# Folding W1·W2 into one query weight, spreading the key and query projections over neighbouring phases, and re-pacing the ScalarE copy-outs

A Trainium2 kernel in raw Bass, reviewed for correctness before it was run.

## The reference

~~~python
import numpy as np
import jax
import jax.numpy as jnp
def _softmax(x, axis=-1):
    return jax.nn.softmax(x, axis=axis)
def _gelu(x):
    return jax.nn.gelu(x, approximate=True)
def _silu(x):
    return jax.nn.silu(x)
def _sigmoid(x):
    return jax.nn.sigmoid(x)
def _layernorm(x, axis=-1, eps=1e-05):
    m = jnp.mean(x, axis=axis, keepdims=True)
    v = jnp.var(x, axis=axis, keepdims=True)
    return (x - m) / jnp.sqrt(v + eps)
def _scatter_add(tgt, idx, src, axis=0):
    return tgt.at[idx].add(src)
def _segment_sum(src, seg, n):
    return jax.ops.segment_sum(src, seg, n)
kernel_name = 'mk_adj_preln_d2_adj_r2_6ecf9d'
def setup_inputs(seed: int=0):
    np.random.seed(seed)
    _w = jnp.asarray
    def _rec_inputs():
        import jax
        import jax.numpy as jnp
        _gk = jax.random.key(seed)
        x = -0.0005207 + 1.001 * jax.random.normal(jax.random.fold_in(_gk, 1), (1354, 256), jnp.float32)
        _w = (1.0 + jnp.arange(1354, dtype=jnp.float32)) ** (-0.5)
        _w = _w / _w.mean()
        _pij = jnp.clip(0.0014771 * _w[:, None] * _w[None, :], 0.0, 1.0)
        _a = jax.random.uniform(jax.random.fold_in(_gk, 2), (1354, 1354)) < _pij
        _a = jnp.logical_or(_a, jnp.eye(1354, dtype=bool))
        _af = _a.astype(jnp.float32)
        _af = _af * jax.random.uniform(jax.random.fold_in(_gk, 3), (1354, 1354), jnp.float32, 0.05, 1)
        adj = _af
        return (x, adj)
    x, adj = _rec_inputs()
    def _L0_gnn_setup():
        import jax, jax.numpy as jnp
        import numpy as np
        N, D_IN, D_ATTN, STEPS, P_NUC, TAU = (2048, 256, 64, 2, 0.9, 1.0)
        LN_EPS = 1e-05
        def _xavier(key, shape):
            fan_in, fan_out = (shape[-2], shape[-1])
            lim = np.sqrt(6.0 / (fan_in + fan_out))
            return jax.random.uniform(key, shape, jnp.float32, -lim, lim)
        def _adj_from_feats(Xa, W1, W2, W3):
            Q = Xa @ W1
            K = Xa @ W3
            logits = Q @ W2 @ K.T / TAU
            idx = jnp.argsort(-logits, axis=1)
            vals = jnp.take_along_axis(logits, idx, axis=1)
            csum = jnp.cumsum(jax.nn.softmax(vals, axis=1), axis=1)
            k_i = jnp.sum(csum < P_NUC, axis=1) + 1
            ranks = jnp.arange(logits.shape[1])[None, :]
            keep_sorted = ranks < k_i[:, None]
            inv = jnp.argsort(idx, axis=1)
            keep = jnp.take_along_axis(keep_sorted, inv, axis=1)
            masked = jnp.where(keep, logits, -jnp.inf)
            return jax.nn.softmax(masked, axis=1)
        key = jax.random.key(seed)
        ks = jax.random.split(key, 9)
        return {'X': jax.random.normal(ks[0], (N, D_IN), jnp.float32), 'S': jax.random.uniform(ks[1], (N, N), jnp.float32), 'W1': _xavier(ks[2], (D_IN, D_ATTN)), 'W2': _xavier(ks[3], (D_ATTN, D_ATTN)), 'W3': _xavier(ks[4], (D_IN, D_ATTN)), 'U1': _xavier(ks[5], (STEPS, D_IN, D_IN)), 'U2': _xavier(ks[6], (STEPS, D_IN, D_IN)), 'U3': _xavier(ks[7], (STEPS, D_IN, D_IN)), 'gamma': jnp.ones((D_IN,), jnp.float32), 'beta': jnp.zeros((D_IN,), jnp.float32)}
    _L0_gnn_all = _L0_gnn_setup()
    _L0_gnn_in = {k: v for k, v in _L0_gnn_all.items() if k in ('W1', 'W2', 'W3', 'U1', 'U2', 'U3', 'gamma', 'beta')}
    del _L0_gnn_all
    def _L1_gnn_setup():
        import jax, jax.numpy as jnp
        import numpy as np
        N = 4096
        D_IN = 256
        D_OUT = 256
        NEG_BIG = -9000000000000000.0
        key = jax.random.key(seed)
        kx, ka, kw, kb, kn, ke = jax.random.split(key, 6)
        x = jax.random.normal(kx, (N, D_IN), dtype=jnp.float32)
        adj = (jax.random.uniform(ka, (N, N)) > 0.9).astype(jnp.float32)
        stdv = 1.0 / np.sqrt(D_OUT)
        weight = jax.random.uniform(kw, (D_IN, D_OUT), minval=-stdv, maxval=stdv, dtype=jnp.float32)
        bias = jax.random.uniform(kb, (D_OUT,), minval=-stdv, maxval=stdv, dtype=jnp.float32)
        node_w = jax.random.uniform(kn, (D_IN, 1), minval=-1.0, maxval=1.0, dtype=jnp.float32)
        stdv_e = 1.0 / np.sqrt(D_IN)
        edge_w = jax.random.uniform(ke, (D_IN, D_IN), minval=-stdv_e, maxval=stdv_e, dtype=jnp.float32)
        return {'x': x, 'adj': adj, 'weight': weight, 'bias': bias, 'node_w': node_w, 'edge_w': edge_w}
    _L1_gnn_all = _L1_gnn_setup()
    _L1_gnn_in = {k: v for k, v in _L1_gnn_all.items() if k in ('weight', 'bias', 'node_w', 'edge_w')}
    del _L1_gnn_all
    return {'x': x, 'adj': adj, 'L0_gnn_W1': _L0_gnn_in['W1'], 'L0_gnn_W2': _L0_gnn_in['W2'], 'L0_gnn_W3': _L0_gnn_in['W3'], 'L0_gnn_U1': _L0_gnn_in['U1'], 'L0_gnn_U2': _L0_gnn_in['U2'], 'L0_gnn_U3': _L0_gnn_in['U3'], 'L0_gnn_gamma': _L0_gnn_in['gamma'], 'L0_gnn_beta': _L0_gnn_in['beta'], 'L1_gnn_weight': _L1_gnn_in['weight'], 'L1_gnn_bias': _L1_gnn_in['bias'], 'L1_gnn_node_w': _L1_gnn_in['node_w'], 'L1_gnn_edge_w': _L1_gnn_in['edge_w']}
def reference(x, adj, L0_gnn_W1, L0_gnn_W2, L0_gnn_W3, L0_gnn_U1, L0_gnn_U2, L0_gnn_U3, L0_gnn_gamma, L0_gnn_beta, L1_gnn_weight, L1_gnn_bias, L1_gnn_node_w, L1_gnn_edge_w):
    import jax
    import jax.numpy as jnp
    def _L0_gnn_ref(X, S, W1, W2, W3, U1, U2, U3, gamma, beta):
        import jax, jax.numpy as jnp
        import numpy as np
        N, D_IN, D_ATTN, STEPS, P_NUC, TAU = (2048, 256, 64, 2, 0.9, 1.0)
        LN_EPS = 1e-05
        def _xavier(key, shape):
            fan_in, fan_out = (shape[-2], shape[-1])
            lim = np.sqrt(6.0 / (fan_in + fan_out))
            return jax.random.uniform(key, shape, jnp.float32, -lim, lim)
        def _adj_from_feats(Xa, W1, W2, W3):
            Q = Xa @ W1
            K = Xa @ W3
            logits = Q @ W2 @ K.T / TAU
            idx = jnp.argsort(-logits, axis=1)
            vals = jnp.take_along_axis(logits, idx, axis=1)
            csum = jnp.cumsum(jax.nn.softmax(vals, axis=1), axis=1)
            k_i = jnp.sum(csum < P_NUC, axis=1) + 1
            ranks = jnp.arange(logits.shape[1])[None, :]
            keep_sorted = ranks < k_i[:, None]
            inv = jnp.argsort(idx, axis=1)
            keep = jnp.take_along_axis(keep_sorted, inv, axis=1)
            masked = jnp.where(keep, logits, -jnp.inf)
            return jax.nn.softmax(masked, axis=1)
        n = X.shape[0]
        S = S + jnp.eye(n, dtype=X.dtype)
        Rf = S / jnp.clip(S.sum(axis=1, keepdims=True), 1e-12)
        Rb = S / jnp.clip(S.sum(axis=0), 1e-12)[:, None]
        Xf, Xb, Xa = (X, X, X)
        Z = jnp.zeros_like(X)
        for s in range(STEPS):
            A = _adj_from_feats(Xa, W1, W2, W3)
            Xf = Rf @ Xf
            Xb = Rb @ Xb
            Xa = A @ Xa
            Z = Z + (Xf @ U1[s] + Xb @ U2[s] + Xa @ U3[s])
        Y = X + Z
        mu = Y.mean(axis=-1, keepdims=True)
        var = Y.var(axis=-1, keepdims=True)
        return (Y - mu) / jnp.sqrt(var + LN_EPS) * gamma + beta
    def _L1_gnn_ref(x, adj, weight, bias, node_w, edge_w):
        import jax, jax.numpy as jnp
        import numpy as np
        N = 4096
        D_IN = 256
        D_OUT = 256
        NEG_BIG = -9000000000000000.0
        node_att = jax.nn.softmax(x @ node_w, axis=0)
        h = x @ edge_w
        e = h @ h.T
        e = jnp.where(adj > 0, e, NEG_BIG)
        edge_att = jax.nn.softmax(e, axis=1)
        combined_att = node_att * edge_att
        support = x @ weight
        output = adj * combined_att @ support
        return output + bias
    h = jnp.maximum(_layernorm(x, axis=-1), 0.0)
    x = x + _L0_gnn_ref(h, adj, L0_gnn_W1, L0_gnn_W2, L0_gnn_W3, L0_gnn_U1, L0_gnn_U2, L0_gnn_U3, L0_gnn_gamma, L0_gnn_beta)
    h = jnp.maximum(_layernorm(x, axis=-1), 0.0)
    x = x + _L1_gnn_ref(h, adj, L1_gnn_weight, L1_gnn_bias, L1_gnn_node_w, L1_gnn_edge_w)
    return x
_drawn_inputs = setup_inputs
def setup_inputs(seed=0):
    import zlib
    import numpy as np
    out = dict(_drawn_inputs(seed))
    spreads = {'L0_gnn_gamma': (1.0, 0.2), 'L0_gnn_beta': (0.0, 0.1)}
    factors = {'L1_gnn_weight': 8.0, 'L1_gnn_bias': 2.719, 'L1_gnn_node_w': 8.0}
    for name, (base, spread) in spreads.items():
        noise = np.random.default_rng([zlib.crc32(name.encode()), seed]).standard_normal(out[name].shape)
        drawn = base * np.exp(spread * noise) if base else spread * noise
        out[name] = jnp.asarray(drawn.astype(out[name].dtype))
    for name, factor in factors.items():
        out[name] = (out[name] * factor).astype(out[name].dtype)
    return out
~~~

## The kernel before

This version passed the check below.

Parts that the change does not touch are left out, as marked.

~~~python
from contextlib import ExitStack
import concourse.bass as bass
from concourse import mybir
F32 = mybir.dt.float32
BF16 = mybir.dt.bfloat16
I32 = mybir.dt.int32
ALU = mybir.AluOpType
ACT = mybir.ActivationFunctionType
AX = mybir.AxisListType
P = 128
P_NUC = 0.9
LN_EPS = 1e-5
NEG_BIG = -9.0e15
HUGE = 1.0e30
HALVINGS = (6, 9)
def gnn_block(nc, x, adj, adj_t, W1, W2, W3, U1, U2, U3, gamma, beta, weight, bias, node_w, edge_w, out):
    N, D = x.shape
    H = W1.shape[1]
    NT = -(-N // P)
    FULL = N // P
    TAIL = N - FULL * P
    DC = D // P
    BANK = 512
    NB = -(-N // BANK)
    TB = BANK // P
    PAD = 8
    assert DC == 2 and N % 2 == 0 and NT == FULL + 1 and TAIL > 0 and NB == 3 and H <= P and 2 * D == BANK
    SHARED = (3, 4)
    OWN = (NT - SHARED[0], NT - SHARED[1])
    LATE = 3
    FIRST = range(0, (NB - 1) * TB)
    REST = range((NB - 1) * TB, NT)
    LOWEST = (1.0 - P_NUC) / N * 0.999
    MAX_ROUNDS = float(-(-N // 8))
    def rows(t):
        return P if t < FULL else TAIL
    def nodes(t):
        return slice(t * P, t * P + rows(t))
    def bank_of(b):
        return slice(b * BANK, min(N, (b + 1) * BANK))
    def bank_len(b):
        return min(N, (b + 1) * BANK) - b * BANK
    with ExitStack() as ctx:
        def sb(name, shape, dt=F32):
            return ctx.enter_context(nc.sbuf_tensor(name, shape, dt))
        def sem(name):
            return ctx.enter_context(nc.semaphore(name))
# ... lines 48 to 54 left out
        reg_u = sb("reg_u", [P, 2, DC, 2, D])
        below = sb("below", [P, N + PAD])
        ST = reg_adj
        E = reg_rows
        h = reg_h[:, :, 0:D]
        hT = reg_t
        XaT = reg_t
        Z = reg_z[:, :].rearrange("p (t d) -> p t d", t=NT)
        FB = reg_mix[:, :].rearrange("p (t d) -> p t d", t=NT)
        h2T = reg_mix[:, 0:DC * N].rearrange("p (c n) -> p c n", c=DC)
        hhT = reg_mix[:, NT * D:NT * D + DC * N].rearrange("p (c n) -> p c n", c=DC)
        AT = reg_at[:, :, :].rearrange("p b (j r) -> p b j r", j=NT)
        Q2T = reg_at[:, 0, 0:N]
        KT = reg_at[:, 1, 0:N]
        QT = below[:, 0:N]
        GT = reg_at[:, 0, 0:2 * D].rearrange("p (b d) -> p b d", b=2)
        share = reg_at[:, 1, 0:4 * D].rearrange("p (b d) -> p b d", b=2)
        unused = reg_at[:, 0, 2 * D:2 * D + N // 2].bitcast(BF16)
        late_share = reg_t[:, 0, 0:4 * D].rearrange("p (b d) -> p b d", b=2)
        dropped = [half[:, i * N:(i + 1) * N] for half in (below[:, 0:N].bitcast(BF16), reg_t[:, 0, :].bitcast(BF16),
                                                           reg_t[:, 1, :].bitcast(BF16)) for i in range(2)]
        U12 = reg_u
        xa = reg_u[:, 0, 0, :, :]
        h2 = xa
        spare = reg_rows[:, 0:5, :].rearrange("p t n -> p (t n)")
        xres = spare[:, 0:NT * D].rearrange("p (t d) -> p t d", t=NT)
        o = NT * D
        gam, bet, bia = (spare[:, o + i * D:o + (i + 1) * D] for i in range(3))
        o += 3 * D
        EW = spare[:, o:o + DC * D].rearrange("p (c d) -> p c d", c=DC)
        o += DC * D
        WN = spare[:, o:o + DC * (D + 1)].rearrange("p (c d) -> p c d", c=DC)
# ... lines 87 to 110 left out
        rounds_i = sb("rounds_i", [NT, 1], I32)
        top = sb("top", [P, 8])
        taken = sb("taken", [P, 8])
        zero8 = sb("zero8", [P, 8])
        cum = sb("cum", [P, 9])
        ps = ctx.enter_context(nc.psum_tensor("ps", [P, 8, BANK], F32))
        x_in, w_in, u_in, st_in, sp_in, adj_in, out_done = (
            sem(n) for n in ("x_in", "w_in", "u_in", "st_in", "sp_in", "adj_in", "out_done"))
        st_diag, const_ready = sem("st_diag"), sem("const_ready")
        w_zero = sem("w_zero")
        var_ready, sd_ready, norm_ready = sem("var_ready"), sem("sd_ready"), sem("norm_ready")
        h_ready, h_turned, hT_ready = sem("h_ready"), sem("h_turned"), sem("hT_ready")
        qk_done, q_copied, k_copied, q2_copied = (sem(n) for n in ("qk_done", "q_copied", "k_copied", "q2_copied"))
        logits_done, max_ready, exp_done = sem("logits_done"), sem("max_ready"), sem("exp_done")
        factor_ready, mid_ready, shared_mass = sem("factor_ready"), sem("mid_ready"), sem("shared_mass")
        sx_done, sx_ready, csum_done, inv_ready = sem("sx_done"), sem("sx_ready"), sem("csum_done"), sem("inv_ready")
        g_turned, gT_ready, gu_done, gu_ready = sem("g_turned"), sem("gT_ready"), sem("gu_done"), sem("gu_ready")
        x3_done, x3_ready, sv_done, sv_ready = sem("x3_done"), sem("x3_ready"), sem("sv_done"), sem("sv_ready")
        share_added = sem("share_added")
        need_ready, need_turned = sem("need_ready"), sem("need_turned")
        A_ready, A_turned, AT_ready, kept_ready = sem("A_ready"), sem("A_turned"), sem("AT_ready"), sem("kept_ready")
        ax_done, xa_ready, xa_turned, xaT_ready = sem("ax_done"), sem("xa_ready"), sem("xa_turned"), sem("xaT_ready")
        y_ready = sem("y_ready")
        xbeta_ready, yn_ready, x1_ready, h2_ready, xb_ready = (
            sem(n) for n in ("xbeta_ready", "yn_ready", "x1_ready", "h2_ready", "xb_ready"))
        h2_turned, h2T_ready, hh_done, hhT_ready = sem("h2_turned"), sem("h2T_ready"), sem("hh_done"), sem("hhT_ready")
        sup_done, sup_ready = sem("sup_done"), sem("sup_ready")
        negm_ready, e_done, em_ready, p_ready, pa_ready = (
            sem(n) for n in ("negm_ready", "e_done", "em_ready", "p_ready", "pa_ready"))
        pa_turned, paT_ready, out_sum, out_ready = (
            sem(n) for n in ("pa_turned", "paT_ready", "out_sum", "out_ready"))
        score_max, score_turned, score_top, score_spread, score_all, score_exp, score_sum, score_tot, natt_ready = (
            sem(n) for n in ("score_max", "score_turned", "score_top", "score_spread", "score_all", "score_exp",
# ... lines 144 to 148 left out
        def bank_at(i):
            return (6 + i) % 8
        def columns(tiles):
            return slice(tiles[0], tiles[-1] + 1)
        HH = ([(m, b) for b in range(NB - 1) for m in range(DC)], [(m, NB - 1) for m in range(DC)])
        HH_BANKS = (5, 3, 4, 5, 5, 3)
# ... lines 155 to 162 left out
        def _(sp):
            sp.dma_start(E[:, 0:FULL, 0:D], x[0:FULL * P, :].rearrange("(t p) d -> p t d", p=P)).then_inc(x_in, 16)
            sp.dma_start(E[0:TAIL, FULL, 0:D], x[FULL * P:N, :]).then_inc(x_in, 16)
            sp.dma_start(W1s[:, :, 0:H], W1.rearrange("(c p) n -> p c n", p=P)).then_inc(w_in, 16)
            sp.dma_start(W3s[:, :, 0:H], W3.rearrange("(c p) n -> p c n", p=P)).then_inc(w_in, 16)
            sp.wait_ge(w_zero, 1)
            sp.dma_start(W2s[0:H, 0:H], W2).then_inc(w_in, 16)
            for k in range(NT):
                sp.dma_start(ST[0:rows(k), k, :], adj_t[nodes(k), :]).then_inc(st_in, 16)
            for s in range(2):
                for dst, U in ((U12[:, 0, :, s, :], U1), (U12[:, 1, :, s, :], U2), (U3s[:, :, s, :], U3)):
                    sp.dma_start(dst, U[s, :, :].rearrange("(c p) n -> p c n", p=P)).then_inc(u_in, 16)
            sp.wait_ge(sv_done, NT)
            for t in range(NT):
                sp.dma_start(adj_n[0:rows(t), t, :], adj[nodes(t), :]).then_inc(adj_in, 16)
            sp.wait_ge(A_turned, NB * (NT + 5))
            sp.dma_start(xres[:, 0:FULL, :], x[0:FULL * P, :].rearrange("(t p) d -> p t d", p=P)).then_inc(sp_in, 16)
            sp.dma_start(xres[0:TAIL, FULL, :], x[FULL * P:N, :]).then_inc(sp_in, 16)
            for dst, src in ((gam, gamma), (bet, beta), (bia, bias)):
                sp.dma_start(dst, src.partition_broadcast(P)).then_inc(sp_in, 16)
            sp.dma_start(EW, edge_w.rearrange("(c p) n -> p c n", p=P)).then_inc(sp_in, 16)
            sp.dma_start(WN[:, :, 0:D], weight.rearrange("(c p) n -> p c n", p=P)).then_inc(sp_in, 16)
# ... lines 185 to 191 left out
        def _(pool):
            G = nc.gpsimd
            G.memset(W2s[:, :], 0.0).then_inc(w_zero, 1)
            if H < P:
                G.memset(W1s[:, :, H:P], 0.0)
# ... lines 197 to 228 left out
            pool.wait_ge(adj_in, 16 * NT)
            pool.wait_ge(A_turned, NB * (NT + 7))
            for t in range(2):
                absent(t)
# ... lines 233 to 246 left out
        def _(act):
            A = nc.scalar
            def copy(dst, src):
                return A.activation(dst, src, ACT.Copy)
            def scaled(dst, src, by):
                return A.activation(dst, src, ACT.Copy, scale=by)
            def roots(n, tiles):
                act.wait_ge(var_ready, n + 1)
                A.activation(sd[:, columns(tiles)], var[:, columns(tiles)], ACT.Sqrt).then_inc(sd_ready, 1)
            def norms(n, tiles):
                roots(n, tiles)
                act.wait_ge(norm_ready, n + 1)
# ... lines 259 to 262 left out
            def h2T_out(t):
                act.wait_ge(h2_turned, t + 1)
                copy(h2T[:, :, nodes(t)], turned_features(3 + t % 2, 0, rows(t))).then_inc(h2T_ready, 1)
            def second_norms(n, tiles):
                roots(n, tiles)
                act.wait_ge(norm_ready, n + 1)
                for t in tiles:
                    r = rows(t)
                    if t >= 2:
                        act.wait_ge(h2_turned, t - 1)
                    A.activation(h2[0:r, t % 2, :], Z[0:r, t, :], ACT.Relu, bias=nmr[0:r, t:t + 1],
                                 scale=rstd[0:r, t:t + 1]).then_inc(h2_ready, 1)
                    if t > tiles[0]:
                        h2T_out(t - 1)
                h2T_out(tiles[-1])
            def hh_out(group):
                first = len(HH[0]) * group
                for i, (m, b) in enumerate(HH[group], start=first):
                    act.wait_ge(hh_done, i + 1)
                    copy(hhT[:, m, bank_of(b)], ps[:, HH_BANKS[i], 0:bank_len(b)]).then_inc(hhT_ready, 1)
            def sup_out(tiles):
                for t in tiles:
                    r = rows(t)
                    act.wait_ge(sup_done, t + 1)
                    copy(support[0:r, t, :], ps[0:r, sup_bank(t), 0:D + 1]).then_inc(sup_ready, 1)
            def projections(s):
                for done, dst, copied in ((1, QT, q_copied), (3, Q2T, q2_copied)):
                    act.wait_ge(qk_done, 3 * s + done)
                    for b in range(NB):
                        last = copy(dst[:, bank_of(b)], ps[:, b, 0:bank_len(b)])
                    last.then_inc(copied, 1)
            def exps(s):
                for t in range(NT):
                    r = rows(t)
                    act.wait_ge(max_ready, s * NT + t + 1)
                    A.activation(E[0:r, t, :], logits_of(t)[0:r, :], ACT.Exp, bias=nmax[0:r, t:t + 1],
                                 accum_out=tot[0:r, t:t + 1]).then_inc(exp_done, 1)
                A.drain()
                A.activation(neg_span[:, :], tot[:, :], ACT.Ln, scale=LOWEST)
                A.drain()
                for k in range(HALVINGS[s] + 1):
                    A.activation(factor[:, k, :], neg_span[:, :], ACT.Exp, scale=-0.5 ** (k + 1))
                A.drain().then_inc(factor_ready, 1)
            def shared_masses(s, k):
                act.wait_ge(mid_ready, sum(HALVINGS[:s]) + k + 1)
                for q in range(SHARED[s]):
                    t = OWN[s] + q
                    r = rows(t)
                    for func, dst in ((ACT.Relu, relu_sum), (ACT.Sign, sign_sum)):
                        A.activation(unused[0:r, :], E[0:r, t, :], func, bias=neg_mid[0:r, q:q + 1],
                                     accum_out=dst[0:r, q:q + 1])
# ... lines 314 to 321 left out
            def sx_out(t):
                r = rows(t)
                act.wait_ge(sx_done, t + 1)
                copy(FB[0:r, t, 0:D + 1], ps[0:r, bank_at(t), 0:D + 1]).then_inc(sx_ready, 1)
            def share_buffer(i):
                if i >= 2:
# ... lines 328 to 331 left out
            def gt_out(t):
                act.wait_ge(g_turned, t + 1)
                if t >= 2:
                    act.wait_ge(gu_done, t - 1)
                copy(GT[:, t % 2, :], ps[:, 4 + t % 2, 0:D]).then_inc(gT_ready, 1)
            def gu_out(t):
                r, b = rows(t), t % 2
# ... lines 339 to 345 left out
            def g_out(t):
# ... lines 347 to 350 left out
                gu_out(t)
            def x3_out(t):
                r = rows(t)
                act.wait_ge(x3_done, t + 1)
                dst = share_buffer(NT + t)
                copy(dst[0:r, 0:D], ps[0:r, bank_at(t), 0:D])
                copy(h[0:r, t, :], ps[0:r, bank_at(t), D:2 * D]).then_inc(x3_ready, 1)
            def sv_out(t):
                r, b = rows(t), sv_bank(t)
                act.wait_ge(sv_done, t + 1)
                dst = share_buffer(2 * NT + t)
                scaled(dst[0:r, 0:D], ps[0:r, b, 0:D], inv_r[0:r, t:t + 1])
                scaled(dst[0:r, D:2 * D], ps[0:r, b, D:2 * D], inv_c[0:r, t:t + 1]).then_inc(sv_ready, 1)
            GU_SLOT = NT + 1
            SV_SLOTS = tuple(7 + (16 * t + 4) // 5 for t in range(NT - LATE))
            def between(s, slot):
                if s == 0:
                    if slot < NT:
                        sx_out(slot)
                        column_sum(slot)
                    if slot == NT:
                        gt_out(0)
                    if GU_SLOT <= slot:
                        g_out(slot - GU_SLOT)
                else:
                    for t in range(2 * slot, min(NT, 2 * slot + 2)):
                        x3_out(t)
                    if slot in SV_SLOTS:
                        sv_out(SV_SLOTS.index(slot))
            def rows_out(base, b, r, turned, ready, n):
                for k in range(NB):
                    act.wait_ge(turned, NB * n + k + 1)
                    j0, j1 = k * TB, min(FULL, (k + 1) * TB)
                    src = ps[:, base + k, :].rearrange("p (j r) -> p j r", j=TB)
                    last = copy(AT[:, b, j0:j1, 0:r], src[:, 0:j1 - j0, 0:r])
                    if k == NB - 1:
                        last = copy(AT[0:TAIL, b, FULL, 0:r], src[0:TAIL, FULL - j0, 0:r])
                    last.then_inc(ready, 1)
            def attend(s):
                act.wait_ge(share_added, NT if s == 0 else 3 * NT - LATE)
                for t in range(NT):
                    g = s * NT + t
                    r, b = rows(t), t % 2
                    if g >= 2:
                        act.wait_ge(ax_done, g - 1)
                    if s == 1 and t < LATE:
                        sv_out(NT - LATE + t)
                    rows_out(3 * b if s == 0 else 0, b, r, A_turned, AT_ready, g)
                    if s == 0:
                        if t >= 1:
                            xaT_out(t - 1)
                        act.wait_ge(ax_done, t + 1)
                        act.wait_ge(kept_ready, t + 1)
                        scaled(xa[0:r, b, :], ps[0:r, 6 + b, 0:D], rkept[0:r, t:t + 1]).then_inc(xa_ready, 1)
                    elif t == NT - 3:
                        norms(1, FIRST)
                    elif t == NT - 2:
                        second_norms(2, FIRST)
                        hh_out(0)
                if s == 0:
                    xaT_out(NT - 1)
            def xaT_out(t):
                act.wait_ge(xa_turned, t + 1)
                copy(XaT[:, :, nodes(t)], turned_features(6 + t % 2, D, rows(t))).then_inc(xaT_ready, 1)
            roots(0, range(NT))
            act.wait_ge(norm_ready, 1)
            for t in range(NT):
                r = rows(t)
                A.activation(h[0:r, t, :], E[0:r, t, 0:D], ACT.Relu, bias=nmr[0:r, t:t + 1],
                             scale=rstd[0:r, t:t + 1]).then_inc(h_ready, 1)
            for s in range(2):
                projections(s)
                exps(s)
                if s == 0:
                    act.wait_ge(st_diag, NT)
                for k in range(HALVINGS[s]):
                    shared_masses(s, k)
                slots = HALVINGS[s] * SHARED[s]
                if s == 0:
                    for t in range(slots - GU_SLOT, NT):
                        g_out(t)
                else:
                    for t in range(NT - LATE):
                        if SV_SLOTS[t] >= slots:
# ... lines 435 to 461 left out
        def _(dve):
            V = nc.vector
            def fence():
                V.drain()
            def variances(tiles):
                fence()
                for t in tiles:
# ... lines 469 to 471 left out
                V.drain().then_inc(var_ready, 1)
            def inverse_roots(n, tiles):
                c = columns(tiles)
                dve.wait_ge(sd_ready, n + 1)
                V.reciprocal(rstd[:, c], sd[:, c])
                fence()
# ... lines 478 to 481 left out
                V.tensor_scalar(t0[:, c], t0[:, c], -0.5, 1.5, ALU.mult, ALU.add)
                fence()
                V.tensor_tensor(rstd[:, c], rstd[:, c], t0[:, c], ALU.mult)
                fence()
                V.scalar_tensor_tensor(nmr[:, c], mv[:, c, 0], -1.0, rstd[:, c], ALU.mult, ALU.mult)
                V.drain().then_inc(norm_ready, 1)
            def x1_statistics(tiles):
                for t in tiles:
                    dve.wait_ge(x1_ready, t + 1)
                    V.bn_stats(stats[0:rows(t), t, :], Z[0:rows(t), t, :])
                variances(tiles)
            def keys(s):
                dve.wait_ge(qk_done, 3 * s + 2)
                for b in range(NB):
                    last = V.tensor_copy(KT[:, bank_of(b)], ps[:, NB + b, 0:bank_len(b)])
                last.then_inc(k_copied, 1)
            def maxima(s):
                for t in range(NT):
                    r = rows(t)
                    dve.wait_ge(logits_done, s * NT + t + 1)
                    V.tensor_reduce(nmax[0:r, t:t + 1], logits_of(t)[0:r, :], AX.X, ALU.max, negate=True)
                    V.drain().then_inc(max_ready, 1)
            def halve(s, k):
                own, shared = OWN[s], SHARED[s]
                V.tensor_scalar(neg_mid[:, 0:shared], mid[:, own:NT], -1.0, None, ALU.mult)
                V.drain().then_inc(mid_ready, 1)
                if s == 1 and k == 1:
                    dve.wait_ge(x3_done, NT)
                buffers = 2 if s == 1 and k == 0 else len(dropped)
                for t in range(own):
                    V.scalar_tensor_tensor(dropped[t % buffers], E[:, t, :], mid[:, t:t + 1], E[:, t, :],
# ... lines 513 to 515 left out
                fence()
                dve.wait_ge(shared_mass, sum(HALVINGS[:s]) + k + 1)
                V.scalar_tensor_tensor(t0[:, 0:shared], sign_sum[:, 0:shared], float(N), mid[:, own:NT], ALU.add, ALU.mult)
                fence()
# ... lines 520 to 533 left out
            def bracket(s):
                dve.wait_ge(factor_ready, s + 1)
                V.tensor_scalar(goal[:, :], tot[:, :], P_NUC, None, ALU.mult)
                V.tensor_scalar(lo[:, :], tot[:, :], LOWEST, None, ALU.mult)
# ... lines 538 to 551 left out
            def inverse_sums():
                dve.wait_ge(csum_done, NT)
                dve.wait_ge(sx_ready, NT)
                V.tensor_scalar(t1[:, :], csum[:, :], 1e-12, None, ALU.max)
                V.tensor_scalar(t0[:, 0:FULL], FB[:, 0:FULL, D], 1e-12, None, ALU.max)
# ... lines 557 to 562 left out
            def round_counts(s):
# ... lines 564 to 570 left out
                V.drain().then_inc(need_ready, 1)
                dve.wait_ge(need_turned, s + 1)
                V.reduce_max(rounds_f[:, :], ps[0:NT, 6 if s == 0 else 1, 0:P], axis=AX.X)
                fence()
# ... lines 575 to 616 left out
            def sum_up(t):
                r, b = rows(t), t % 2
                dve.wait_ge(share_added, 2 * NT + t + 1)
                dve.wait_ge(ax_done, NT + t + 1)
                V.scalar_tensor_tensor(Z[0:r, t, :], ps[0:r, 6 + b, 0:D], rkept[0:r, t:t + 1], Z[0:r, t, :],
                                       ALU.mult, ALU.add).then_inc(y_ready, 1)
# ... lines 623 to 630 left out
            fence()
            dve.wait_ge(x_in, 32)
            for t in range(NT):
                V.bn_stats(stats[0:rows(t), t, :], E[0:rows(t), t, 0:D])
            variances(range(NT))
            inverse_roots(0, range(NT))
            for t in range(NT):
                dve.wait_ge(h_turned, t + 1)
                V.tensor_copy(hT[:, :, nodes(t)], turned_features(6 + t % 2, 0, rows(t))).then_inc(hT_ready, 1)
            count = V.alloc_register("rounds")
            for s in range(2):
# ... lines 642 to 651 left out
            def masked(t):
                r, b = rows(t), t % 2
                dve.wait_ge(e_done, t + 1)
                dve.wait_ge(negm_ready, t + 1)
                if t >= 2:
                    dve.wait_ge(pa_turned, NB * (t - 1))
                V.tensor_tensor_reduce(out=em[0:r, b, :], in0=logits_of(0)[0:r, :], in1=negm[0:r, b, :],
                                       scale=1.0, scalar=-3.0e38, op0=ALU.add, op1=ALU.max,
# ... lines 660 to 663 left out
            def weighted(t):
                r, b = rows(t), t % 2
                dve.wait_ge(p_ready, t + 1)
                V.tensor_tensor(em[0:r, b, :], em[0:r, b, :], adj_n[0:r, t, :], ALU.mult).then_inc(pa_ready, 1)
            def factors(t):
# ... lines 669 to 672 left out
            def output(t):
                r = rows(t)
                dve.wait_ge(out_sum, t + 1)
                dve.wait_ge(xb_ready, t + 1)
                V.scalar_tensor_tensor(Z[0:r, t, :], ps[0:r, 6 + t % 2, 0:D], final[0:r, t:t + 1], Z[0:r, t, :],
                                       ALU.mult, ALU.add).then_inc(out_ready, 1)
            masked(0)
            weighted(0)
            dve.wait_ge(sup_ready, NT)
            V.tensor_copy(score[:, 0:FULL], support[:, 0:FULL, D])
            V.tensor_copy(score[:, FULL:NT], support[:, 0, D:D + 1])
# ... lines 684 to 687 left out
            V.drain().then_inc(score_max, 1)
            dve.wait_ge(score_turned, 1)
            V.tensor_reduce(nall[0:1, :], ps[0:1, 7, 0:P], AX.X, ALU.max, negate=True)
            V.drain().then_inc(score_top, 1)
            dve.wait_ge(score_spread, 1)
            V.tensor_copy(nall[:, :], ps[:, 7, 0:1])
            V.drain().then_inc(score_all, 1)
            dve.wait_ge(score_exp, 1)
            V.reduce_sum(ncol[:, :], natt[:, :], axis=AX.X)
            V.drain().then_inc(score_sum, 1)
            dve.wait_ge(score_tot, 1)
            V.reciprocal(ntot[:, :], ps[:, 7, 0:1])
            fence()
# ... lines 701 to 705 left out
                if t < NT:
                    masked(t)
                if t >= 3:
                    output(t - 3)
                if t < NT:
                    weighted(t)
                    factors(t)
        @block.tensor
        def _(pe):
            T = nc.tensor
            def turn(dst, src, r):
                return T.transpose(dst, src, ident[0:r, 0:r])
            def turn_h():
                for t in range(NT):
                    r, b = rows(t), t % 2
                    pe.wait_ge(h_ready, t + 1)
                    if t >= 2:
                        pe.wait_ge(hT_ready, t - 1)
                    for c in range(DC):
                        last = turn(ps[:, 6 + b, c * P:c * P + r], h[0:r, t, c * P:(c + 1) * P], r)
                    last.then_inc(h_turned, 1)
            def turn_h2(tiles):
                for t in tiles:
                    r, b = rows(t), t % 2
                    pe.wait_ge(h2_ready, t + 1)
                    if t >= 2:
                        pe.wait_ge(h2T_ready, t - 1)
                    for c in range(DC):
                        last = turn(ps[:, 3 + b, c * P:c * P + r], h2[0:r, b, c * P:(c + 1) * P], r)
                    last.then_inc(h2_turned, 1)
            def hh(group):
                pe.wait_ge(h2T_ready, (FIRST, REST)[group][-1] + 1)
                first = len(HH[0]) * group
                for i, (m, b) in enumerate(HH[group], start=first):
                    if i >= 3:
                        pe.wait_ge(hhT_ready, 1 + HH_BANKS[0:i].index(HH_BANKS[i]) if i == 3 else len(HH[0]))
                    for c in range(DC):
                        last = T.matmul(ps[:, HH_BANKS[i], 0:bank_len(b)], EW[:, c, m * P:(m + 1) * P],
                                        h2T[:, c, bank_of(b)], start=(c == 0), stop=(c == DC - 1))
                    last.then_inc(hh_done, 1)
            def sup(tiles):
                for t in tiles:
                    r = rows(t)
                    if t - 2 >= tiles[0]:
                        pe.wait_ge(sup_ready, t - 1)
                    for c in range(DC):
                        last = T.matmul(ps[0:r, sup_bank(t), 0:D + 1], h2T[:, c, nodes(t)], WN[:, c, :],
                                        start=(c == 0), stop=(c == DC - 1))
                    last.then_inc(sup_done, 1)
            def projections(s, XT):
                for base, W in ((0, W1s), (NB, W3s)):
                    for b in range(NB):
                        for c in range(DC):
                            last = T.matmul(ps[:, base + b, 0:bank_len(b)], W[:, c, :], XT[:, c, bank_of(b)],
                                            start=(c == 0), stop=(c == DC - 1))
                    last.then_inc(qk_done, 1)
                pe.wait_ge(q_copied, s + 1)
                for b in range(NB):
                    last = T.matmul(ps[:, b, 0:bank_len(b)], W2s[:, :], QT[:, bank_of(b)], start=True, stop=True)
                last.then_inc(qk_done, 1)
            def logits(s):
                pe.wait_ge(q2_copied, s + 1)
                pe.wait_ge(k_copied, s + 1)
                for t in range(NT):
                    r = rows(t)
                    if t >= 2:
                        pe.wait_ge(exp_done, s * NT + t - 1)
                    for b in range(NB):
                        last = T.matmul(ps[0:r, 3 * (t % 2) + b, 0:bank_len(b)], Q2T[:, nodes(t)], KT[:, bank_of(b)],
                                        start=True, stop=True)
                    last.then_inc(logits_done, 1)
            def sx():
                pe.wait_ge(st_diag, NT)
                for t in range(NT):
# ... lines 780 to 819 left out
            def sv(t):
                r = rows(t)
                if t < NT - LATE:
                    pe.wait_ge(x3_ready, min(NT, t + NT - 7))
                for k in range(NT):
                    q = rows(k)
                    last = T.matmul(ps[0:r, sv_bank(t), :], ST[0:q, k, nodes(t)], FB[0:q, k, :],
                                    start=(k == 0), stop=(k == NT - 1))
                last.then_inc(sv_done, 1)
            def turn_blocks(base, src, r, done):
                for j in range(NT):
                    last = turn(ps[0:rows(j), base + j // TB, (j % TB) * P:(j % TB) * P + r], src[:, nodes(j)], r)
                    if j % TB == TB - 1 or j == NT - 1:
                        last.then_inc(done, 1)
            def weigh(t, n, rhs, ready, done):
                r, b = rows(t), t % 2
                for j in range(NT):
                    q = rows(j)
                    if j % TB == 0:
                        pe.wait_ge(ready, NB * n + j // TB + 1)
                    last = T.matmul(ps[0:r, 6 + b, 0:D], AT[0:q, b, j, 0:r], rhs[0:q, j, 0:D],
                                    start=(j == 0), stop=(j == NT - 1))
                last.then_inc(done, 1)
            def turn_xa(t):
                r, b = rows(t), t % 2
                pe.wait_ge(xa_ready, t + 1)
                for c in range(DC):
                    last = turn(ps[:, 6 + b, D + c * P:D + c * P + r], xa[0:r, b, c * P:(c + 1) * P], r)
                last.then_inc(xa_turned, 1)
            def attend(s):
                for t in range(NT):
                    g = s * NT + t
                    if s == 1 and t < LATE:
                        sv(NT - LATE + t)
                    pe.wait_ge(A_ready, g + 1)
                    if s == 0 and t >= 2:
                        pe.wait_ge(AT_ready, NB * (g - 1))
                    if s == 1 and t >= 1:
                        pe.wait_ge(AT_ready, NB * g)
                    turn_blocks(3 * (t % 2) if s == 0 else 0, E[0:rows(t), t, :], rows(t), A_turned)
                    if s == 0 and t >= 1:
                        turn_xa(t - 1)
                    if t >= 2:
                        if s == 0:
                            pe.wait_ge(xaT_ready, t - 1)
                        else:
                            pe.wait_ge(y_ready, t - 1)
                    weigh(t, g, h, AT_ready, ax_done)
                    if s == 1 and t == NT - 2:
                        pe.wait_ge(sv_ready, NT)
                        pe.wait_ge(sp_in, 16 * 8)
                        turn_h2(FIRST)
                        hh(0)
                if s == 0:
                    turn_xa(NT - 1)
            def turn_needs(s):
                pe.wait_ge(need_ready, s + 1)
                turn(ps[0:NT, 6 if s == 0 else 1, 0:P], need[:, :], P).then_inc(need_turned, 1)
            pe.wait_ge(const_ready, 3)
            turn_h()
            pe.wait_ge(hT_ready, NT)
            pe.wait_ge(w_in, 16 * 3)
            projections(0, hT)
            logits(0)
            sx()
            pe.wait_ge(u_in, 16 * 6)
            pe.wait_ge(sx_ready, NT)
            turn_g(0)
            for t in range(NT):
                if t + 1 < NT:
                    turn_g(t + 1)
                gu(t)
                if t == 6:
                    turn_needs(0)
            pe.wait_ge(gu_ready, NT)
            attend(0)
            pe.wait_ge(xaT_ready, NT)
            projections(1, XaT)
            logits(1)
            x3()
            for t in range(NT - LATE):
                sv(t)
            pe.wait_ge(sv_ready, 1)
            turn_needs(1)
            pe.wait_ge(sv_ready, NT - LATE)
            attend(1)
            pe.wait_ge(AT_ready, 2 * NB * NT)
            sup(FIRST)
            pe.wait_ge(hhT_ready, len(HH[0]))
            turn_h2(REST)
            hh(1)
            def edges(t):
                r = rows(t)
                if t >= 1:
                    pe.wait_ge(em_ready, t)
                for b in range(NB):
                    for c in range(DC):
                        last = T.matmul(ps[0:r, b, 0:bank_len(b)], hhT[:, c, nodes(t)], hhT[:, c, bank_of(b)],
# ... lines 918 to 926 left out
            pe.wait_ge(score_max, 1)
            turn(ps[0:1, 7, 0:P], nmx[:, :], P).then_inc(score_turned, 1)
            pe.wait_ge(score_top, 1)
            T.matmul(ps[:, 7, 0:1], ones_row, nall[0:1, :], start=True, stop=True).then_inc(score_spread, 1)
            pe.wait_ge(score_sum, 1)
            T.matmul(ps[:, 7, 0:1], ones_all[:, :], ncol[:, :], start=True, stop=True).then_inc(score_tot, 1)
            for t in range(NT + 1):
                if 1 <= t < NT - 1:
                    edges(t + 1)
                if t < NT:
                    pe.wait_ge(pa_ready, t + 1)
                    if t >= 1:
                        pe.wait_ge(paT_ready, NB * t)
                    turn_blocks(3, em[0:rows(t), t % 2, :], rows(t), pa_turned)
                if t >= 1:
# ... lines 942 to 947 left out
_INS = ['x', 'adj', 'adj_t', 'L0_gnn_W1', 'L0_gnn_W2', 'L0_gnn_W3', 'L0_gnn_U1', 'L0_gnn_U2', 'L0_gnn_U3',
        'L0_gnn_gamma', 'L0_gnn_beta', 'L1_gnn_weight', 'L1_gnn_bias', 'L1_gnn_node_w', 'L1_gnn_edge_w']
def kernel(**inputs):
# ... lines 951 to 957 left out
    for name in _INS:
        a = _np.ascontiguousarray(laid_out[name])
        arrays[f"in_{name}_dram"] = a
        args.append(nc.dram_tensor(f"in_{name}_dram", a.shape, _mybir.dt.from_np(a.dtype), kind="ExternalInput").ap())
    y = nc.dram_tensor("out_0_dram", inputs['x'].shape, _mybir.dt.float32, kind="ExternalOutput").ap()
# ... lines 963 to 966 left out
~~~

## The change

The query path now multiplies W1 by W2 once at the start, overwrites `W1s` with the product, and so drops the intermediate Q, its copy to SBUF and the dependent W2 matmul from both steps. Projections are issued per 512-column bank as soon as the needed transposed tiles exist: between groups of `turn_h` in step 0, and inside `attend(0)` for the keys of step 1. To free banks 3 to 5 for those keys, `attend(0)` turns its blocks through banks 0 to 2 only. The x3 copy-outs of step 1 are spread to one per ScalarE slot, so that they weigh less on the first halvings.

~~~diff
--- before.py
+++ after.py
@@ -65,9 +65,9 @@
         hhT = reg_mix[:, NT * D:NT * D + DC * N].rearrange("p (c n) -> p c n", c=DC)
         AT = reg_at[:, :, :].rearrange("p b (j r) -> p b j r", j=NT)
         Q2T = reg_at[:, 0, 0:N]
         KT = reg_at[:, 1, 0:N]
-        QT = below[:, 0:N]
+        W1T = below[:, 0:DC * P]
         GT = reg_at[:, 0, 0:2 * D].rearrange("p (b d) -> p b d", b=2)
         share = reg_at[:, 1, 0:4 * D].rearrange("p (b d) -> p b d", b=2)
         unused = reg_at[:, 0, 2 * D:2 * D + N // 2].bitcast(BF16)
         late_share = reg_t[:, 0, 0:4 * D].rearrange("p (b d) -> p b d", b=2)
@@ -119,9 +119,11 @@
         st_diag, const_ready = sem("st_diag"), sem("const_ready")
         w_zero = sem("w_zero")
         var_ready, sd_ready, norm_ready = sem("var_ready"), sem("sd_ready"), sem("norm_ready")
         h_ready, h_turned, hT_ready = sem("h_ready"), sem("h_turned"), sem("hT_ready")
-        qk_done, q_copied, k_copied, q2_copied = (sem(n) for n in ("qk_done", "q_copied", "k_copied", "q2_copied"))
+        w1_turned, w1T_ready, w12_done, w12_ready = (
+            sem(n) for n in ("w1_turned", "w1T_ready", "w12_done", "w12_ready"))
+        k_done, q2_done, k_copied, q2_copied = (sem(n) for n in ("k_done", "q2_done", "k_copied", "q2_copied"))
         logits_done, max_ready, exp_done = sem("logits_done"), sem("max_ready"), sem("exp_done")
         factor_ready, mid_ready, shared_mass = sem("factor_ready"), sem("mid_ready"), sem("shared_mass")
         sx_done, sx_ready, csum_done, inv_ready = sem("sx_done"), sem("sx_ready"), sem("csum_done"), sem("inv_ready")
         g_turned, gT_ready, gu_done, gu_ready = sem("g_turned"), sem("gT_ready"), sem("gu_done"), sem("gu_ready")
@@ -284,14 +286,12 @@
                 for t in tiles:
                     r = rows(t)
                     act.wait_ge(sup_done, t + 1)
                     copy(support[0:r, t, :], ps[0:r, sup_bank(t), 0:D + 1]).then_inc(sup_ready, 1)
-            def projections(s):
-                for done, dst, copied in ((1, QT, q_copied), (3, Q2T, q2_copied)):
-                    act.wait_ge(qk_done, 3 * s + done)
-                    for b in range(NB):
-                        last = copy(dst[:, bank_of(b)], ps[:, b, 0:bank_len(b)])
-                    last.then_inc(copied, 1)
+            def queries(s):
+                for b in range(NB):
+                    act.wait_ge(q2_done, NB * s + b + 1)
+                    copy(Q2T[:, bank_of(b)], ps[:, b, 0:bank_len(b)]).then_inc(q2_copied, 1)
             def exps(s):
                 for t in range(NT):
                     r = rows(t)
                     act.wait_ge(max_ready, s * NT + t + 1)
@@ -372,10 +372,10 @@
                         gt_out(0)
                     if GU_SLOT <= slot:
                         g_out(slot - GU_SLOT)
                 else:
-                    for t in range(2 * slot, min(NT, 2 * slot + 2)):
-                        x3_out(t)
+                    if slot < NT:
+                        x3_out(slot)
                     if slot in SV_SLOTS:
                         sv_out(SV_SLOTS.index(slot))
             def rows_out(base, b, r, turned, ready, n):
                 for k in range(NB):
@@ -394,9 +394,9 @@
                     if g >= 2:
                         act.wait_ge(ax_done, g - 1)
                     if s == 1 and t < LATE:
                         sv_out(NT - LATE + t)
-                    rows_out(3 * b if s == 0 else 0, b, r, A_turned, AT_ready, g)
+                    rows_out(0, b, r, A_turned, AT_ready, g)
                     if s == 0:
                         if t >= 1:
                             xaT_out(t - 1)
                         act.wait_ge(ax_done, t + 1)
@@ -411,16 +411,20 @@
                     xaT_out(NT - 1)
             def xaT_out(t):
                 act.wait_ge(xa_turned, t + 1)
                 copy(XaT[:, :, nodes(t)], turned_features(6 + t % 2, D, rows(t))).then_inc(xaT_ready, 1)
+            act.wait_ge(w1_turned, 1)
+            copy(W1T, ps[:, 0, 0:DC * P]).then_inc(w1T_ready, 1)
+            act.wait_ge(w12_done, 1)
+            copy(W1s[:, :, :].rearrange("p c n -> p (c n)"), ps[:, 1, 0:DC * P]).then_inc(w12_ready, 1)
             roots(0, range(NT))
             act.wait_ge(norm_ready, 1)
             for t in range(NT):
                 r = rows(t)
                 A.activation(h[0:r, t, :], E[0:r, t, 0:D], ACT.Relu, bias=nmr[0:r, t:t + 1],
                              scale=rstd[0:r, t:t + 1]).then_inc(h_ready, 1)
             for s in range(2):
-                projections(s)
+                queries(s)
                 exps(s)
                 if s == 0:
                     act.wait_ge(st_diag, NT)
                 for k in range(HALVINGS[s]):
@@ -490,9 +494,9 @@
                     dve.wait_ge(x1_ready, t + 1)
                     V.bn_stats(stats[0:rows(t), t, :], Z[0:rows(t), t, :])
                 variances(tiles)
             def keys(s):
-                dve.wait_ge(qk_done, 3 * s + 2)
+                dve.wait_ge(k_done, NB * (s + 1))
                 for b in range(NB):
                     last = V.tensor_copy(KT[:, bank_of(b)], ps[:, NB + b, 0:bank_len(b)])
                 last.then_inc(k_copied, 1)
             def maxima(s):
@@ -714,10 +718,19 @@
         def _(pe):
             T = nc.tensor
             def turn(dst, src, r):
                 return T.transpose(dst, src, ident[0:r, 0:r])
-            def turn_h():
-                for t in range(NT):
+            def weights():
+                for c in range(DC):
+                    last = turn(ps[:, 0, c * P:(c + 1) * P], W1s[:, c, :], P)
+                last.then_inc(w1_turned, 1)
+                pe.wait_ge(w1T_ready, 1)
+                for c in range(DC):
+                    last = T.matmul(ps[:, 1, c * P:(c + 1) * P], W1T[:, c * P:(c + 1) * P], W2s[:, :],
+                                    start=True, stop=True)
+                last.then_inc(w12_done, 1)
+            def turn_h(tiles):
+                for t in tiles:
                     r, b = rows(t), t % 2
                     pe.wait_ge(h_ready, t + 1)
                     if t >= 2:
                         pe.wait_ge(hT_ready, t - 1)
@@ -751,21 +764,16 @@
                     for c in range(DC):
                         last = T.matmul(ps[0:r, sup_bank(t), 0:D + 1], h2T[:, c, nodes(t)], WN[:, c, :],
                                         start=(c == 0), stop=(c == DC - 1))
                     last.then_inc(sup_done, 1)
-            def projections(s, XT):
-                for base, W in ((0, W1s), (NB, W3s)):
-                    for b in range(NB):
-                        for c in range(DC):
-                            last = T.matmul(ps[:, base + b, 0:bank_len(b)], W[:, c, :], XT[:, c, bank_of(b)],
-                                            start=(c == 0), stop=(c == DC - 1))
-                    last.then_inc(qk_done, 1)
-                pe.wait_ge(q_copied, s + 1)
-                for b in range(NB):
-                    last = T.matmul(ps[:, b, 0:bank_len(b)], W2s[:, :], QT[:, bank_of(b)], start=True, stop=True)
-                last.then_inc(qk_done, 1)
+            def project(b, base, W, XT, XT_ready, done):
+                pe.wait_ge(XT_ready, min(NT, (b + 1) * TB))
+                for c in range(DC):
+                    last = T.matmul(ps[:, base + b, 0:bank_len(b)], W[:, c, :], XT[:, c, bank_of(b)],
+                                    start=(c == 0), stop=(c == DC - 1))
+                last.then_inc(done, 1)
             def logits(s):
-                pe.wait_ge(q2_copied, s + 1)
+                pe.wait_ge(q2_copied, NB * (s + 1))
                 pe.wait_ge(k_copied, s + 1)
                 for t in range(NT):
                     r = rows(t)
                     if t >= 2:
@@ -851,21 +859,21 @@
                     g = s * NT + t
                     if s == 1 and t < LATE:
                         sv(NT - LATE + t)
                     pe.wait_ge(A_ready, g + 1)
-                    if s == 0 and t >= 2:
-                        pe.wait_ge(AT_ready, NB * (g - 1))
-                    if s == 1 and t >= 1:
+                    if t >= 1:
                         pe.wait_ge(AT_ready, NB * g)
-                    turn_blocks(3 * (t % 2) if s == 0 else 0, E[0:rows(t), t, :], rows(t), A_turned)
+                    turn_blocks(0, E[0:rows(t), t, :], rows(t), A_turned)
                     if s == 0 and t >= 1:
                         turn_xa(t - 1)
                     if t >= 2:
                         if s == 0:
                             pe.wait_ge(xaT_ready, t - 1)
                         else:
                             pe.wait_ge(y_ready, t - 1)
                     weigh(t, g, h, AT_ready, ax_done)
+                    if s == 0 and t > TB and t % TB == 1:
+                        project(t // TB - 1, NB, W3s, XaT, xaT_ready, k_done)
                     if s == 1 and t == NT - 2:
                         pe.wait_ge(sv_ready, NT)
                         pe.wait_ge(sp_in, 16 * 8)
                         turn_h2(FIRST)
@@ -875,12 +883,18 @@
             def turn_needs(s):
                 pe.wait_ge(need_ready, s + 1)
                 turn(ps[0:NT, 6 if s == 0 else 1, 0:P], need[:, :], P).then_inc(need_turned, 1)
             pe.wait_ge(const_ready, 3)
-            turn_h()
-            pe.wait_ge(hT_ready, NT)
             pe.wait_ge(w_in, 16 * 3)
-            projections(0, hT)
+            weights()
+            for b in range(NB + 1):
+                if b < NB:
+                    turn_h(range(b * TB, min(NT, (b + 1) * TB)))
+                if b >= 1:
+                    project(b - 1, NB, W3s, hT, hT_ready, k_done)
+                    if b == 1:
+                        pe.wait_ge(w12_ready, 1)
+                    project(b - 1, 0, W1s, hT, hT_ready, q2_done)
             logits(0)
             sx()
             pe.wait_ge(u_in, 16 * 6)
             pe.wait_ge(sx_ready, NT)
@@ -892,10 +906,11 @@
                 if t == 6:
                     turn_needs(0)
             pe.wait_ge(gu_ready, NT)
             attend(0)
-            pe.wait_ge(xaT_ready, NT)
-            projections(1, XaT)
+            project(NB - 1, NB, W3s, XaT, xaT_ready, k_done)
+            for b in range(NB):
+                project(b, 0, W1s, XaT, xaT_ready, q2_done)
             logits(1)
             x3()
             for t in range(NT - LATE):
                 sv(t)
~~~

## The check

The check is the build for the chip, then a run in the instruction-level simulator with its race detector on. The run must end, and the outputs must be finite and agree with the reference within bounds. The ways it can end:

A. it passes
B. a data race: two accesses to the same memory (SBUF, PSUM or DRAM) that nothing orders, a PSUM bank conflict among them
C. a semaphore race: a wait that different increments can meet, or an increment or clear that is not ordered with a wait and can change what the wait sees
D. deadlock or hang: instructions wait on each other for ever, whether the build finds the cycle, the simulator stops, or the run times out
E. NaN or inf turns up in an output or on the way
F. wrong values: finite, but they differ from the reference by more than the check allows
G. a read of memory that was never written or still holds another tile's data, or an access out of bounds
H. the build refuses the kernel: no space, an operand or instruction that the hardware rules do not allow, or a check of the builder such as low-precision accumulation
I. the chip stops the program with an error

## The review, before the run

Numbers: N=1354, NT=11, NB=3, TB=4, DC=2, LATE=3, HALVINGS=(6, 9), SHARED=(3, 4).

**Weight fold.** `turn` gives W1ᵀ in bank 0, and ScalarE copies it to `W1T`. `T.matmul(..., W1T[:, c * P:(c + 1) * P], W2s[:, :])` gives W1_c·W2 in bank 1, which is copied over `W1s`. The pairs `w1_turned`/`w1T_ready` and `w12_done`/`w12_ready` order every step. Bank 0 or 1 is rewritten by a query projection only after `w12_ready`. The padding columns of `W1s` and the unused rows of `W2s` are zeroed, and PE still waits for `const_ready` and `w_in` first. The layout is right, and the reassociation costs only fp32 rounding. `below` has no visible earlier writer in these columns.

**Step 0 projections.** `project(b)` waits `min(NT, (b + 1) * TB)` = 4, 8, 11 on `hT_ready`, which matches columns 0:512, 512:1024 and 1024:1354. Keys go to banks 3–5 and queries to banks 0–2, while `turn_h` uses 6 and 7. `k_done` reaches 3 and `q2_done` reaches 3. `logits(0)` waits for `q2_copied` 3 and `k_copied` 1. This is safe.

**attend(0).** All blocks pass through banks 0–2, guarded by `pe.wait_ge(AT_ready, NB * g)` for t ≥ 1. The early keys run at t=5 (bank 3, `xaT_ready` ≥ 4) and t=9 (bank 4, ≥ 8). PE has already waited for `t - 1`, which is 4 and 8, so this adds no cycle. The third key bank follows the loop. `keys(1)` waits for `k_done` 6, so `KT` overwrites `AT[:, 1]` only after every `weigh` has finished. `Q2T` is likewise written only after the loop. This is safe.

**Step 1 copy-outs: the place that deserves the least trust.** `x3_out(t)` takes `share_buffer(NT + t)`, indices 11..21. `sv_out(t)` takes `share_buffer(2 * NT + t)`, indices 22 and up. `share` has two halves, and `share_added` counts additions in index order: `attend` waits for NT and 3·NT−LATE, and `sum_up` waits for 2·NT+t+1. The body of `if i >= 2:` is not shown. For index i to be safe it must wait until index i−2 has been added, which is `share_added` ≥ i−1.

Before, two x3 tiles per slot put x3_out(10) in slot 5. `SV_SLOTS` = 7, 11, 14, 17, 20, 23, 27, 30, so every x3 preceded every sv. Now `if slot < NT: x3_out(slot)` runs x3 in slots 0..10, while `SV_SLOTS` still starts at 7.

At slot 7 ScalarE runs x3_out(7), index 18, and then sv_out(0), index 22.
- Its `sv_done` ≥ 1 can be met, since sv(0) needs only `x3_ready` 4.
- `share_buffer(22)` needs `share_added` ≥ 21, which includes x3 tiles 8 and 9 (indices 19 and 20).
- ScalarE would copy those out in slots 8 and 9, behind this very wait. At most 11 + 8 = 19 additions can occur.

The other engines then stop as well. The engine that adds shares waits for the ninth x3 tile. PE stops at sv(5), which needs `x3_ready` 9. VectorE stops on `shared_mass` for k=1, because slot 7 is the last of that halving. Nothing else can raise `share_added`.

If the hidden wait were looser, sv_out(0) would take a half out of turn, which would be a race or a wrong sum. Two halves and in-order counting make the blocking wait by far the likelier form.

**Also checked.** x3 PSUM reuse needs only `x3_ready` 3 by tile 10, reached by slot 2, so `x3_done` NT for `halve(1, 1)` still arrives. The `A_turned` totals used by SP and Pool are unchanged. The net gain is four semaphores. The two W12 matmuls cover disjoint columns and need no accumulation. Every operand shape fits.

Chances: A 4%, B 2%, C 1%, D 89%, E 0.5%, F 1.5%, G 1%, H 0.5%, I 0.5%.

Forecast: D

## The result

The version deadlocked.

~~~text
DeadlockException: Deadlock detected!
simulate(): machine quiescent with 46 timeline(s) still parked — deadlock:
  core 0 I-2125: parked on SemWait { wait: SyncWait { sync_type: semaphore, id: 129, ant_name: Some("shared_mass"), wait_mode: sem_ge_imm, wait_value: Some(9), wait_reg: None }, receive_overhead_ns: 7 }
  core 0 I-2126: parked on DeviceAcquire { device: Engine { engine: DVE, component: WAIT_STAGE }, role: OTHER, parts: DeviceParts { mask: 65535, mode: 0 } }
  core 0 I-233: parked on SemWait { wait: SyncWait { sync_type: semaphore, id: 139, ant_name: Some("x3_ready"), wait_mode: sem_ge_imm, wait_value: Some(9), wait_reg: None }, receive_overhead_ns: 35 }
  core 0 I-234: parked on DeviceAcquire { device: Engine { engine: Pool, component: WAIT_STAGE }, role: OTHER, parts: DeviceParts { mask: 65535, mode: 0 } }
  core 0 I-3769: parked on DeviceAcquire { device: Engine { engine: PE, component: WAIT_STAGE }, role: OTHER, parts: DeviceParts { mask: 65535, mode: 0 } }
  core 0 I-3769: parked on SemWait { wait: SyncWait { sync_type: semaphore, id: 139, ant_name: Some("x3_ready"), wait_mode: sem_ge_imm, wait_value: Some(9), wait_reg: None }, receive_overhead_ns: 29 }
  core 0 I-3770: parked on DeviceAcquire { device: Engine { engine: PE, component: WAIT_STAGE }, role: OTHER, parts: DeviceParts { mask: 65535, mode: 0 } }
  core 0 I-3771: parked on DeviceAcquire { device: Engine { engine: PE, component: WAIT_STAGE }, role: OTHER, parts: DeviceParts { mask: 65535, mode: 0 } }
  core 0 I-3772: parked on DeviceAcquire { device: Engine { engine: PE, component: WAIT_STAGE }, role: OTHER, parts: DeviceParts { mask: 65535, mode: 0 } }
  core 0 I-3773: parked on DeviceAcquire { device: Engine { engine: PE, component: WAIT_STAGE }, role: OTHER, parts: DeviceParts { mask: 65535, mode: 0 } }
  core 0 I-3774: parked on DeviceAcquire { device: Engine { engine: PE, component: WAIT_STAGE }, role: OTHER, parts: DeviceParts { mask: 65535, mode: 0 } }
  core 0 I-3775: parked on DeviceAcquire { device: Engine { engine: PE, component: WAIT_STAGE }, role: OTHER, parts: DeviceParts { mask: 65535, mode: 0 } }
  core 0 I-3776: parked on DeviceAcquire { device: Engine { engine: PE, component: WAIT_STAGE }, role: OTHER, parts: DeviceParts { mask: 65535, mode: 0 } }
  core 0 I-3777: parked on DeviceAcquire { device: Engine { engine: PE, component: ISSUE_QUEUE }, role: OTHER, parts: DeviceParts { mask: 65535, mode: 0 } }
[cut]
~~~

## The repair

A later version passed the same check. Against the failing version:

~~~diff
--- before.py
+++ after.py
@@ -367,20 +367,20 @@
                 if s == 0:
                     if slot < NT:
                         sx_out(slot)
                         column_sum(slot)
                     if slot == NT:
                         gt_out(0)
                     if GU_SLOT <= slot:
                         g_out(slot - GU_SLOT)
                 else:
-                    if slot < NT:
-                        x3_out(slot)
+                    for t in range(NT * slot // SV_SLOTS[0], min(NT, NT * (slot + 1) // SV_SLOTS[0])):
+                        x3_out(t)
                     if slot in SV_SLOTS:
                         sv_out(SV_SLOTS.index(slot))
             def rows_out(base, b, r, turned, ready, n):
                 for k in range(NB):
                     act.wait_ge(turned, NB * n + k + 1)
                     j0, j1 = k * TB, min(FULL, (k + 1) * TB)
                     src = ps[:, base + k, :].rearrange("p (j r) -> p j r", j=TB)
                     last = copy(AT[:, b, j0:j1, 0:r], src[:, 0:j1 - j0, 0:r])
                     if k == NB - 1:
~~~

## Why

**The fault.** In step 1, `between` now runs

`if slot < NT:`
`x3_out(slot)`

while `SV_SLOTS` still begins at 7. With NT = 11 and LATE = 3 it is 7, 11, 14, 17, 20, 23, 27, 30. In ScalarE's code order this gives x3_out(7), then sv_out(0) in the same slot, then x3_out(8), x3_out(9) and x3_out(10) in slots 8 to 10. The old range put out two x3 tiles per slot and finished with tile 10 in slot 5, before any sv.

Both copy-outs take halves from one sequence: `share_buffer(NT + t)` for x3 and `share_buffer(2 * NT + t)` for sv. sv_out(0) is index 22. `share` has two halves, so index 22 may be written only after index 20 has been added, which means `share_added` of at least 21. Indices 19 and 20 are x3 tiles 8 and 9.

**The cycle.**
- ScalarE reaches sv_out(0) first; x3_out(8) stands later in its code.
- Pool reaches index 19 before index 20 and waits for the ninth x3 tile: `x3_ready`, `wait_value: Some(9)`. It has added 11 + 8 = 19 by then.
- ScalarE therefore waits for Pool's additions, and Pool waits for a copy that ScalarE makes only after that wait.

**The other engines in the printed part of the message are victims.**
- PE waits for `x3_ready` 9. By `min(NT, t + NT - 7)` that is t = 5, so sv(0) to sv(4) were issued before it and `sv_done` does not hold sv_out(0).
- VectorE waits for `shared_mass` 9 = 6 + 2 + 1, which is k = 2. In k = 1 it passed `dve.wait_ge(x3_done, NT)`, so x3 on PE was finished. In k = 2 it signals `mid_ready` before it waits, so ScalarE is not held there.

Pool waiting for the ninth tile also means the eighth, x3_out(7), was signalled. ScalarE therefore stands between the end of x3_out(7) and the end of x3_out(8). x3_out(8), index 19, needs only index 17 added, and Pool is past that. The wait inside sv_out(0) remains.

**The repair.** The new range spreads NT tiles over the `SV_SLOTS[0]` = 7 slots before the first sv:

| slot | x3 tiles |
|---|---|
| 0 | 0 |
| 1 | 1, 2 |
| 2 | 3 |
| 3 | 4, 5 |
| 4 | 6 |
| 5 | 7, 8 |
| 6 | 9, 10 |

From slot 7 on the range is empty. Indices 11 to 21 are thus always taken before 22, and Pool can reach 21 without any later ScalarE instruction. This cures the order and silences nothing.

The repair touches nothing else. The W1·W2 fold, the per-bank projections, the early keys in `attend(0)` and the move to banks 0 to 2 have no part in the deadlock; all of them are in the version that passed.

**Not settled.** ScalarE's own parked line is cut off. The wait inside `share_buffer` and Pool's adding loop are not printed, so the threshold of 21 is inferred from the two halves. The parked values and the repair agree with it.

## On a chip

Yes: ScalarE and Pool would wait on each other's semaphores for ever, and the run would end in an execution timeout. This rests on the order of the waits in the code, the one inside `share_buffer` being inferred, and on the Trainium skill's page "Debugging Trainium Hangs", which names an unsatisfiable set of semaphore waits as a cause of kernel hangs.

## The review in hindsight

The review was right, in both letter and cause. The deciding step was to list, in ScalarE's order, the share index each slot takes, and to see 22 (sv_out(0)) come before 19 and 20. It then counted at most 19 additions against the 21 needed, and predicted PE stopping at sv(5) and the adder at the ninth x3 tile. Both parked waits show `x3_ready` 9.

One detail was wrong: "VectorE stops on `shared_mass` for k=1, because slot 7 is the last of that halving." It assumed that the halving's increment comes after the slot's copy-outs. The message shows a wait for 9, which is 6 + 2 + 1, so the increment for k = 1 had already arrived and VectorE stopped one halving later. The placement of that increment is in lines left out above, so the step was a guess; it does not touch the cycle.

## What to carry to other kernels

When copy-outs are re-paced over slots, list for each producing engine the order in which it takes indices of a shared ring of buffers, and compare it with the order in which the consumer frees them. A producer that takes a later index before an earlier one can wait for work that stands behind itself in its own queue; here the ring holds two, and index 22 needed index 20 freed before ScalarE had taken 19 or 20. Where one schedule must finish before another starts, derive its pace from the other's first slot, as the repair does with `SV_SLOTS[0]`.
